# A change to a kernel

A Trainium2 kernel in Tile for eight cores. Each change is traced through the code before it is run; then its result is given, and at the end why.

## The inputs

From the reference program:

~~~python
kernel_name = 'mk_adaln_d1_jaxref_r8_c98aa2'
~~~

The reference program's inputs, by name, type and shape, before any split over the cores:

~~~text
L0_attn_x: bfloat16 [2, 2048, 128]
L0_attn_a_param: bfloat16 [128]
L0_attn_w_in: bfloat16 [8, 16, 16]
L0_attn_w_a: bfloat16 [8, 16, 16]
L0_ffn_rw1: bfloat16 [128, 512]
L0_ffn_rb1: bfloat16 [512]
L0_ffn_rw2: bfloat16 [512, 8]
L0_ffn_rb2: bfloat16 [8]
L0_ffn_w1: bfloat16 [8, 128, 512]
L0_ffn_b1: bfloat16 [8, 512]
L0_ffn_w2: bfloat16 [8, 512, 128]
L0_ffn_b2: bfloat16 [8, 128]
L0_c: bfloat16 [2, 128]
L0_wmod: bfloat16 [128, 768]
~~~

## The kernel

This version passes the check below. Lines that stand in the diff are not repeated here, as marked.

~~~python
import numpy as np
import concourse.bass as bass
from concourse import mybir
from concourse.libnrt import (
    PhysicalAddress,
    get_dma_mask_from_physical,
    logical_to_physical_core_id,
# ... lines 8 to 19 stand in the diff
NCH = 8
def input_shard_spec():
    return {
        "L0_attn_x": ("core_a", ("core_b", "hbm"), None),
        "L0_c": ("core_a", None),
# ... lines 25 to 325 stand in the diff
~~~

## The check

Each version is built for the chip and then run in the instruction-level simulator with its race detector on. The run must end, and the outputs must be finite and agree with the reference within bounds. A version can fail by a data race, a semaphore race, a deadlock, NaN or inf, wrong values, a read of memory that it has not written, or a refusal by the build. The simulator fills memory that was never written with NaN and refuses most reads of bytes that still belong to an earlier tile. Tile gives a tile its slot at its first write; tiles of one tag take their slots in the order in which the code first writes them, while other ready work may be reordered; a deadlock over slots is found when the kernel is built.

## Change 1, to the kernel above

~~~diff
--- before.py
+++ after.py
@@ -8,12 +8,14 @@
 )
 F32 = mybir.dt.float32
 BF16 = mybir.dt.bfloat16
+U32 = mybir.dt.uint32
 ALU = mybir.AluOpType
 ACT = mybir.ActivationFunctionType
 ET = mybir.EngineType
 P = 128
 NJ = 4
 T = 512
+H = 256
 NE = 8
 HID = 512
 KT = 4
@@ -25,301 +27,369 @@
     }
 def kernel(tc, ins, outs):
     nc = tc.nc
+    V, S, G, PE = nc.vector, nc.scalar, nc.gpsimd, nc.tensor
     out = outs[0]
     x_d = ins["L0_attn_x"]
-    sel_np = np.zeros((8, 16, 6), np.float32)
+    sel_np = np.zeros((8, 8, 3), np.float32)
     for c in range(8):
         for s in range(3):
             r = c - 3 + s
             if r >= c - c % 4:
-                sel_np[c, 2 * r, s] = 1.0
-                sel_np[c, 2 * r + 1, 3 + s] = 1.0
+                sel_np[c, r, s] = 1.0
     sel_d = nc.inline_tensor(sel_np, name="carry_sel")
     with (
         tc.sbuf_pool(name="const", bufs=1) as cp,
         tc.sbuf_pool(name="work", bufs=3) as wp,
-        tc.psum_pool(name="pmisc", bufs=2) as pm,
-        tc.psum_pool(name="pup", bufs=3) as pu,
+        tc.psum_pool(name="pmisc", bufs=1) as pm,
+        tc.psum_pool(name="pup", bufs=2) as pu,
         tc.psum_pool(name="py", bufs=2) as py,
         tc.psum_pool(name="px", bufs=1) as px,
+        tc.manual_schedule(engines={ET.DVE, ET.Activation, ET.Pool, ET.PE, ET.SP}),
     ):
-        x_sb = cp.tile([P, NJ, P], BF16, name="x_sb")
+        def ct(shape, dt, name):
+            return cp.tile(shape, dt, name=name)
+        x_sb = ct([P, NJ, P], BF16, "x_sb")
         nc.sync.dma_start(out=x_sb[:], in_=x_d[0].rearrange("(p j) d -> p j d", j=NJ))
-        wcat = cp.tile([P, 2, 16], BF16, name="wcat")
+        c_sb = ct([P, 1], BF16, "c_sb")
+        S.dma_start(out=c_sb[:], in_=ins["L0_c"][:, :].rearrange("o d -> d o"))
+        wcat = ct([P, 2, 16], BF16, "wcat")
         nc.sync.dma_start(out=wcat[:, 0, :], in_=ins["L0_attn_w_a"][:, :, :].rearrange("h d e -> (h d) e"))
+        ap_sb = ct([P, 1], BF16, "ap_sb")
+        S.dma_start(out=ap_sb[:], in_=ins["L0_attn_a_param"][:].rearrange("(d o) -> d o", o=1))
         nc.sync.dma_start(out=wcat[:, 1, :], in_=ins["L0_attn_w_in"][:, :, :].rearrange("h d e -> (h d) e"))
-        c_sb = cp.tile([P, 1], BF16, name="c_sb")
-        nc.scalar.dma_start(out=c_sb[:], in_=ins["L0_c"][:, :].rearrange("o d -> d o"))
-        ap_sb = cp.tile([P, 1], BF16, name="ap_sb")
-        nc.scalar.dma_start(out=ap_sb[:], in_=ins["L0_attn_a_param"][:].rearrange("(d o) -> d o", o=1))
-        wmod = cp.tile([P, 6 * P], BF16, name="wmod")
-        nc.scalar.dma_start(out=wmod[:], in_=ins["L0_wmod"][:, :])
-        rw1 = cp.tile([P, HID], BF16, name="rw1")
-        nc.sync.dma_start(out=rw1[:], in_=ins["L0_ffn_rw1"][:, :])
-        w1 = cp.tile([P, NE, HID], BF16, name="w1")
-        w2 = cp.tile([P, NE, KT, P], BF16, name="w2")
+        wmod = ct([P, 6 * P], BF16, "wmod")
+        S.dma_start(out=wmod[:], in_=ins["L0_wmod"][:, :])
+        S.preload_act_table_set("natural_log_exp_and_others")
+        w1 = ct([P, NE, HID], BF16, "w1")
+        w2 = ct([P, NE, KT, P], BF16, "w2")
+        b1 = ct([1, NE, HID], BF16, "b1")
+        nc.sync.dma_start(out=b1[:], in_=ins["L0_ffn_b1"][:, :].rearrange("(o e) h -> o e h", o=1))
         for h in range(2):
             es = slice(4 * h, 4 * h + 4)
             nc.sync.dma_start(out=w1[:, es, :], in_=ins["L0_ffn_w1"][es].rearrange("e d h -> d e h"))
-            nc.sync.dma_start(out=w2[:, es, :, :], in_=ins["L0_ffn_w2"][es].rearrange("e (p k) d -> p e k d", k=KT))
-        rb1 = cp.tile([P, KT], BF16, name="rb1")
-        nc.gpsimd.dma_start(out=rb1[:], in_=ins["L0_ffn_rb1"][:].rearrange("(p k) -> p k", k=KT))
-        b1 = cp.tile([P, NE, KT], BF16, name="b1")
-        nc.gpsimd.dma_start(out=b1[:], in_=ins["L0_ffn_b1"][:, :].rearrange("e (p k) -> p e k", k=KT))
-        rw2 = cp.tile([P, KT, NE], BF16, name="rw2")
-        nc.gpsimd.dma_start(out=rw2[:], in_=ins["L0_ffn_rw2"][:, :].rearrange("(p k) e -> p k e", k=KT))
-        rb2 = cp.tile([1, NE], BF16, name="rb2")
-        nc.gpsimd.dma_start(out=rb2[:], in_=ins["L0_ffn_rb2"][:].rearrange("(o e) -> o e", o=1))
-        b2 = cp.tile([NE, P], BF16, name="b2")
-        nc.gpsimd.dma_start(out=b2[:], in_=ins["L0_ffn_b2"][:, :])
-        sel = cp.tile([16, 6], F32, name="sel")
+        sel = ct([8, 3], F32, "sel")
         pid = nc.sync.partition_id()
         nc.sync.dma_start(out=sel[:], in_=sel_d[bass.ds(pid, 1), :, :].rearrange("o r s -> (o r) s"))
-        ones = cp.tile([P, P], BF16, name="ones")
-        nc.vector.memset(ones[:], 1.0)
-        ident = cp.tile([P, P], BF16, name="ident")
-        nc.gpsimd.affine_select(ident[:], ones[:], pattern=[[-1, P]], compare_op=ALU.is_equal, fill=0.0, base=0, channel_multiplier=1)
-        identf = cp.tile([P, P], F32, name="identf")
-        nc.gpsimd.tensor_copy(identf[:], ident[:])
-        hm0 = cp.tile([P, NCH], BF16, name="hm0")
-        nc.gpsimd.affine_select(hm0[:], ones[:, 0:NCH], pattern=[[-16, NCH]], compare_op=ALU.is_ge, fill=0.0, base=0, channel_multiplier=1)
-        hm = cp.tile([P, NCH], BF16, name="hm")
-        nc.gpsimd.affine_select(hm[:], hm0[:], pattern=[[16, NCH]], compare_op=ALU.is_ge, fill=0.0, base=15, channel_multiplier=-1)
-        iot = cp.tile([P, NE], F32, name="iot")
-        nc.gpsimd.iota(iot[:], pattern=[[1, NE]], base=0, channel_multiplier=0, allow_small_or_imprecise_dtypes=True)
-        iotu = cp.tile([P, NE], mybir.dt.uint32, name="iotu")
-        nc.gpsimd.iota(iotu[:], pattern=[[1, NE]], base=0, channel_multiplier=0)
-        bd = cp.tile([P, 2, NCH, 16], BF16, name="bd")
-        for g in range(2):
-            nc.vector.tensor_tensor(
-                bd[:, g], wcat[:, g, :].unsqueeze(1).to_broadcast([P, NCH, 16]),
-                hm[:].unsqueeze(2).to_broadcast([P, NCH, 16]), ALU.mult)
-        nc.scalar.preload_act_table_set("natural_log_exp_and_others")
-        spe = cp.tile([P, 4], F32, name="spe")
-        nc.vector.scalar_tensor_tensor(spe[:, 0:1], ap_sb[:], -1.0, ap_sb[:], ALU.mult, ALU.min)
-        nc.scalar.activation(spe[:, 1:2], spe[:, 0:1], ACT.Exp)
-        nc.scalar.activation(spe[:, 2:3], spe[:, 1:2], ACT.Ln, bias=1.0)
-        nc.vector.scalar_tensor_tensor(spe[:, 3:4], ap_sb[:], 0.0, spe[:, 2:3], ALU.max, ALU.add)
-        m8 = cp.tile([P, 1], F32, name="m8")
-        nc.vector.tensor_scalar(m8[:], spe[:, 3:4], -8.0, None, ALU.mult)
-        m16 = cp.tile([P, 1], F32, name="m16")
-        nc.vector.tensor_scalar(m16[:], spe[:, 3:4], -16.0, None, ALU.mult)
-        eps = cp.tile([P, 1], F32, name="eps")
-        nc.vector.memset(eps[:], 1e-5)
-        onep = cp.tile([P, 1], F32, name="onep")
-        nc.vector.memset(onep[:], 1.0 + 2.0 ** -23)
-        sc = cp.tile([P, 3], F32, name="sc")
-        nc.scalar.activation(sc[:, 0:1], c_sb[:], ACT.Exp, scale=-1.0)
-        nc.vector.tensor_scalar(sc[:, 1:2], sc[:, 0:1], 1.0, None, ALU.add)
-        nc.vector.reciprocal(sc[:, 1:2], sc[:, 1:2])
-        nc.vector.tensor_tensor(sc[:, 2:3], sc[:, 1:2], c_sb[:], ALU.mult)
-        schl = cp.tile([P, 2], BF16, name="schl")
-        nc.vector.tensor_copy(schl[:, 0:1], sc[:, 2:3])
-        nc.vector.tensor_tensor(schl[:, 1:2], sc[:, 2:3], schl[:, 0:1], ALU.subtract)
+        nc.sync.dma_start(out=w2[:, 0:4], in_=ins["L0_ffn_w2"][0:4].rearrange("e (p k) d -> p e k d", k=KT))
+        rw1 = ct([P, HID], BF16, "rw1")
+        nc.sync.dma_start(out=rw1[:], in_=ins["L0_ffn_rw1"][:, :])
+        rb1 = ct([P, KT], BF16, "rb1")
+        nc.sync.dma_start(out=rb1[:], in_=ins["L0_ffn_rb1"][:].rearrange("(p k) -> p k", k=KT))
+        rw2 = ct([P, KT, NE], BF16, "rw2")
+        nc.sync.dma_start(out=rw2[:], in_=ins["L0_ffn_rw2"][:, :].rearrange("(p k) e -> p k e", k=KT))
+        rb2 = ct([1, NE], BF16, "rb2")
+        nc.sync.dma_start(out=rb2[:], in_=ins["L0_ffn_rb2"][:].rearrange("(o e) -> o e", o=1))
+        b2 = ct([NE, P], BF16, "b2")
+        nc.sync.dma_start(out=b2[:], in_=ins["L0_ffn_b2"][:, :])
+        nc.sync.dma_start(out=w2[:, 4:8], in_=ins["L0_ffn_w2"][4:8].rearrange("e (p k) d -> p e k d", k=KT))
+        ones = ct([P, P], BF16, "ones")
+        G.memset(ones[:], 1.0)
+        ident = ct([P, P], BF16, "ident")
+        G.affine_select(ident[:], ones[:], pattern=[[-1, P]], compare_op=ALU.is_equal, fill=0.0, base=0, channel_multiplier=1)
+        hm0 = ct([P, NCH], BF16, "hm0")
+        G.affine_select(hm0[:], ones[:, 0:NCH], pattern=[[-16, NCH]], compare_op=ALU.is_ge, fill=0.0, base=0, channel_multiplier=1)
+        hm = ct([P, NCH], BF16, "hm")
+        G.affine_select(hm[:], hm0[:], pattern=[[16, NCH]], compare_op=ALU.is_ge, fill=0.0, base=15, channel_multiplier=-1)
+        identf = ct([P, P], F32, "identf")
+        G.tensor_copy(identf[:], ident[:])
+        am = ct([P, P], BF16, "am")
+        G.affine_select(am[:], ident[:], pattern=[[0, P]], compare_op=ALU.is_ge, fill=-1.0, base=126, channel_multiplier=-1)
+        last = ct([1, P], BF16, "last")
+        G.memset(last[:], 0.0)
+        G.memset(last[:, P - 1:P], 1.0)
+        iot = ct([P, NE], F32, "iot")
+        G.iota(iot[:], pattern=[[1, NE]], base=0, channel_multiplier=0, allow_small_or_imprecise_dtypes=True)
+        eps = ct([P, 1], F32, "eps")
+        V.memset(eps[:], 1e-5)
+        quart = ct([P, 1], F32, "quart")
+        V.memset(quart[:], 0.25 * (1.0 + 2.0 ** -22))
+        xhs = [ct([P, H], BF16, "xh%d" % h) for h in range(2)]
+        for h in range(2):
+            V.memset(xhs[h][:], 1.0)
+        sc = ct([P, 3], F32, "sc")
+        S.activation(sc[:, 0:1], c_sb[:], ACT.Exp, scale=-1.0)
+        V.tensor_scalar(sc[:, 1:2], sc[:, 0:1], 1.0, None, ALU.add)
+        V.reciprocal(sc[:, 1:2], sc[:, 1:2])
+        V.tensor_tensor(sc[:, 2:3], sc[:, 1:2], c_sb[:], ALU.mult)
+        schl = ct([P, 2], BF16, "schl")
+        V.tensor_copy(schl[:, 0:1], sc[:, 2:3])
+        V.tensor_tensor(schl[:, 1:2], sc[:, 2:3], schl[:, 0:1], ALU.subtract)
+        st = ct([P, NJ, 6], F32, "st")
+        mv = ct([P, NJ, 2], F32, "mv")
+        rs = ct([P, NJ], F32, "rs")
+        for j in range(NJ):
+            V.bn_stats(st[:, j, :], x_sb[:, j, :])
+        for j in range(NJ):
+            V.bn_aggr(mv[:, j, :], st[:, j, :])
+        S.activation(rs[:], mv[:, :, 1], ACT.Ln, bias=eps[:])
+        S.activation(rs[:], rs[:], ACT.Exp, scale=-0.5)
+        spe = ct([P, 6], F32, "spe")
+        V.scalar_tensor_tensor(spe[:, 0:1], ap_sb[:], -1.0, ap_sb[:], ALU.mult, ALU.min)
+        S.activation(spe[:, 1:2], spe[:, 0:1], ACT.Exp)
+        S.activation(spe[:, 2:3], spe[:, 1:2], ACT.Ln, bias=1.0)
+        S.preload_act_table_set("exp_and_others")
         pmod = pm.tile([P, 6 + P], F32, name="pmod", tag="misc")
         for m in range(6):
             for s in range(2):
-                nc.tensor.matmul(pmod[:, m:m + 1], lhsT=wmod[:, m * P:(m + 1) * P], rhs=schl[:, s:s + 1], start=s == 0, stop=s == 1)
+                PE.matmul(pmod[:, m:m + 1], lhsT=wmod[:, m * P:(m + 1) * P], rhs=schl[:, s:s + 1], start=s == 0, stop=s == 1)
         for s in range(2):
-            nc.tensor.matmul(pmod[:, 6:6 + P], lhsT=schl[:, s:s + 1].to_broadcast([P, P]), rhs=wmod[:, 5 * P:6 * P], start=s == 0, stop=s == 1)
-        mod = cp.tile([P, 6], F32, name="mod")
-        nc.vector.tensor_copy(mod[:], pmod[:, 0:6])
-        modp = cp.tile([P, 6], F32, name="modp")
-        nc.vector.tensor_scalar(modp[:], mod[:], 1.0, None, ALU.add)
+            PE.matmul(pmod[:, 6:6 + P], lhsT=schl[:, s:s + 1].to_broadcast([P, P]), rhs=wmod[:, 5 * P:6 * P], start=s == 0, stop=s == 1)
+        xn = ct([P, NJ, P], BF16, "xn")
+        for j in range(NJ):
+            V.tensor_scalar(xn[:, j, :], x_sb[:, j, :], mv[:, j, 0:1], rs[:, j:j + 1], ALU.subtract, ALU.mult)
+        pxt = pu.tile([P, P, NJ], F32, name="pxt", tag="up")
+        for j in range(NJ):
+            PE.matmul(pxt[:, :, j], lhsT=xn[:, j, :], rhs=ident[:], start=True, stop=True)
+        mod = ct([P, 6], F32, "mod")
+        V.tensor_copy(mod[:], pmod[:, 0:6])
+        modp = ct([P, 6], F32, "modp")
+        V.tensor_scalar(modp[:], pmod[:, 0:6], 1.0, None, ALU.add)
+        bd = ct([P, 2, NCH, 16], BF16, "bd")
+        for g in range(2):
+            V.tensor_tensor(
+                bd[:, g], wcat[:, g, :].unsqueeze(1).to_broadcast([P, NCH, 16]),
+                hm[:].unsqueeze(2).to_broadcast([P, NCH, 16]), ALU.mult)
+        hT = ct([P, T], BF16, "hT")
+        pxf = pxt[:].rearrange("d p j -> d (p j)")
+        V.tensor_scalar(hT[:, 0:H], pxf[:, 0:H], modp[:, 1:2], mod[:, 0:1], ALU.mult, ALU.add)
+        S.activation(hT[:, H:T], pxf[:, H:T], ACT.Identity, scale=modp[:, 1:2], bias=mod[:, 0:1])
+        pg = pu.tile([P, 2, T], F32, name="pg", tag="up")
+        for g in range(2):
+            for h in range(2):
+                hs = slice(h * H, h * H + H)
+                PE.matmul(pg[:, g, hs], lhsT=bd[:, g].rearrange("p a b -> p (a b)"), rhs=hT[:, hs], start=True, stop=True, skip_group_check=True)
+        V.scalar_tensor_tensor(spe[:, 3:4], ap_sb[:], 0.0, spe[:, 2:3], ALU.max, ALU.add)
+        V.tensor_scalar(spe[:, 4:5], spe[:, 3:4], -4.0, None, ALU.mult)
+        V.tensor_scalar(spe[:, 5:6], spe[:, 3:4], -4.0 * T, None, ALU.mult)
         def clamp_gate(dst, src, shape, nm):
-            sg = cp.tile(shape, F32, name="sg_" + nm)
-            mg = cp.tile(shape, F32, name="mg_" + nm)
-            nc.vector.tensor_scalar(sg[:], src, 0.0, 2.0, ALU.is_ge, ALU.mult)
-            nc.vector.tensor_scalar(mg[:], src, -1.0, None, ALU.mult)
-            nc.vector.scalar_tensor_tensor(mg[:], mg[:], 0.25, src, ALU.max, ALU.max)
-            nc.vector.scalar_tensor_tensor(dst, sg[:], -1.0, mg[:], ALU.add, ALU.mult)
-        ga = cp.tile([P, 1], F32, name="ga")
+            sg = ct(shape, F32, "sg_" + nm)
+            mg = ct(shape, F32, "mg_" + nm)
+            V.tensor_scalar(sg[:], src, 0.0, 2.0, ALU.is_ge, ALU.mult)
+            V.tensor_scalar(mg[:], src, -1.0, None, ALU.mult)
+            V.scalar_tensor_tensor(mg[:], mg[:], 0.25, src, ALU.max, ALU.max)
+            V.scalar_tensor_tensor(dst, sg[:], -1.0, mg[:], ALU.add, ALU.mult)
+        ga = ct([P, 1], F32, "ga")
         clamp_gate(ga[:], mod[:, 2:3], [P, 1], "a")
-        gb = cp.tile([P, P], F32, name="gb")
+        gb = ct([P, P], BF16, "gb")
+        ta = ct([P, T], F32, "ta")
+        sta = ct([P, 1], F32, "sta")
+        S.activation(ta[:], pg[:, 0, :], ACT.Tanh, scale=0.5, accum_out=sta[:])
+        av = ct([P, T], F32, "av")
+        S.activation(av[:], ta[:], ACT.Exp, scale=spe[:, 4:5], bias=spe[:, 4:5])
+        tx = ct([P, T], F32, "tx")
+        S.activation(tx[:], pg[:, 1, :], ACT.Tanh, scale=0.5)
+        at = ct([P, 1], F32, "at")
+        S.activation(at[:], sta[:], ACT.Exp, scale=spe[:, 4:5], bias=spe[:, 5:6])
+        S.preload_act_table_set("sqrt_and_others")
+        a2 = ct([P, T], F32, "a2")
+        u = ct([P, T], F32, "u")
+        om = ct([P, T], F32, "om")
+        bv = ct([P, T], F32, "bv")
+        yl = ct([P, T], F32, "yl")
+        V.tensor_tensor(a2[:], av[:], av[:], ALU.mult)
+        V.scalar_tensor_tensor(u[:], tx[:], 1.0, hT[:], ALU.add, ALU.mult)
         clamp_gate(gb[:], pmod[:, 6:6 + P], [P, P], "b")
-        gbb = cp.tile([P, P], BF16, name="gbb")
-        nc.vector.tensor_copy(gbb[:], gb[:])
-        w2g = cp.tile([P, NE, KT, P], BF16, name="w2g")
-        for e in range(NE):
-            nc.gpsimd.tensor_tensor(w2g[:, e], w2[:, e], gbb[:].unsqueeze(1).to_broadcast([P, KT, P]), ALU.mult)
-        b2g = cp.tile([NE, P], BF16, name="b2g")
-        nc.vector.tensor_tensor(b2g[:], b2[:], gb[0:NE, :], ALU.mult)
-        def layernorm(dst, src, nm):
-            st = cp.tile([P, NJ, 6], F32, name="st_" + nm)
-            mv = cp.tile([P, NJ, 2], F32, name="mv_" + nm)
-            rs = cp.tile([P, NJ], F32, name="rs_" + nm)
-            for j in range(NJ):
-                nc.vector.bn_stats(st[:, j, :], src[:, j, :])
-            for j in range(NJ):
-                nc.vector.bn_aggr(mv[:, j, :], st[:, j, :])
-            nc.scalar.activation(rs[:], mv[:, :, 1], ACT.Ln, bias=eps[:])
-            nc.scalar.activation(rs[:], rs[:], ACT.Exp, scale=-0.5)
-            for j in range(NJ):
-                nc.vector.tensor_scalar(dst[:, j, :], src[:, j, :], mv[:, j, 0:1], rs[:, j:j + 1], ALU.subtract, ALU.mult)
-        xn = cp.tile([P, NJ, P], BF16, name="xn")
-        layernorm(xn, x_sb, "a")
-        pxt = pm.tile([P, P, NJ], F32, name="pxt", tag="misc")
-        for j in range(NJ):
-            nc.tensor.matmul(pxt[:, :, j], lhsT=xn[:, j, :], rhs=ident[:], start=True, stop=True)
-        hT = cp.tile([P, T], BF16, name="hT")
-        nc.vector.tensor_scalar(hT[:], pxt[:].rearrange("d p j -> d (p j)"), modp[:, 1:2], mod[:, 0:1], ALU.mult, ALU.add)
-        pga = pu.tile([P, T], F32, name="pga", tag="up")
-        nc.tensor.matmul(pga[:], lhsT=bd[:, 0].rearrange("p a b -> p (a b)"), rhs=hT[:], start=True, stop=True)
-        pgx = pu.tile([P, T], F32, name="pgx", tag="up")
-        nc.tensor.matmul(pgx[:], lhsT=bd[:, 1].rearrange("p a b -> p (a b)"), rhs=hT[:], start=True, stop=True)
-        ea = cp.tile([P, T], F32, name="ea")
-        nc.scalar.activation(ea[:], pga[:], ACT.Exp, scale=-1.0)
-        ex = cp.tile([P, T], F32, name="ex")
-        nc.scalar.activation(ex[:], pgx[:], ACT.Exp, scale=-1.0)
-        la = cp.tile([P, T], F32, name="la")
-        sla = cp.tile([P, 1], F32, name="sla")
-        nc.vector.tensor_scalar(ea[:], ea[:], 1.0, None, ALU.add)
-        nc.vector.reciprocal(la[:], ea[:])
-        u = cp.tile([P, T], F32, name="u")
-        nc.vector.tensor_scalar(ex[:], ex[:], 1.0, None, ALU.add)
-        nc.vector.reciprocal(ex[:], ex[:])
-        nc.vector.scalar_tensor_tensor(u[:], ex[:], ga[:], hT[:], ALU.mult, ALU.mult)
-        om = cp.tile([P, T], F32, name="om")
-        nc.scalar.activation(om[:], la[:], ACT.Exp, scale=m16[:])
-        nc.scalar.activation(om[:], om[:], ACT.Ln, scale=-1.0, bias=onep[:])
-        nc.scalar.activation(om[:], om[:], ACT.Exp, scale=0.5)
-        av = cp.tile([P, T], F32, name="av")
-        nc.scalar.activation(av[:], la[:], ACT.Exp, scale=m8[:])
-        ab = cp.tile([P, 2], F32, name="ab")
-        bv = cp.tile([P, T], F32, name="bv")
-        nc.vector.tensor_tensor(bv[:], u[:], om[:], ALU.mult)
-        yl = cp.tile([P, T], F32, name="yl")
-        nc.vector.tensor_tensor_scan(yl[:], av[:], bv[:], 0.0, ALU.mult, ALU.add)
-        acum = cp.tile([P, T], F32, name="acum")
-        nc.vector.tensor_tensor_scan(acum[:], av[:], av[:], 1.0, ALU.mult, ALU.bypass)
-        nc.vector.tensor_copy(ab[:, 1:2], yl[:, T - 1:T])
-        nc.vector.tensor_copy(ab[:, 0:1], acum[:, T - 1:T])
-        pab = pm.tile([2, P], F32, name="pab", tag="misc")
-        nc.tensor.matmul(pab[:], lhsT=ab[:], rhs=identf[:], start=True, stop=True)
-        abT = cp.tile([2, P], F32, name="abT")
-        nc.vector.tensor_copy(abT[:], pab[:])
-        recv = cp.tile([16, P], F32, name="recv")
+        amod = ct([P, P], BF16, "amod")
+        V.tensor_scalar(amod[:], am[:], modp[:, 4:5], None, ALU.mult)
+        V.tensor_copy(amod[:, P - 1:P], mod[:, 3:4])
+        for h in range(2):
+            hs = slice(h * H, h * H + H)
+            S.activation(om[:, hs], a2[:, hs], ACT.Sqrt, scale=-0.25, bias=quart[:])
+        for h in range(2):
+            hs = slice(h * H, h * H + H)
+            V.scalar_tensor_tensor(bv[:, hs], u[:, hs], ga[:], om[:, hs], ALU.mult, ALU.mult)
+            V.tensor_tensor_scan(yl[:, hs], av[:, hs], bv[:, hs], 0.0 if h == 0 else yl[:, H - 1:H], ALU.mult, ALU.add)
+        pab = pm.tile([1, 2, P], F32, name="pab", tag="misc")
+        PE.matmul(pab[:, 0, :], lhsT=at[:], rhs=identf[:], start=True, stop=True)
+        PE.matmul(pab[:, 1, :], lhsT=yl[:, T - 1:T], rhs=identf[:], start=True, stop=True)
+        abT = ct([1, 2 * P], F32, "abT")
+        V.tensor_copy(abT[:], pab[:].rearrange("o a d -> o (a d)"))
+        w2g = ct([P, NE, KT, P], BF16, "w2g")
+        def scale_w2(eng, e):
+            eng.tensor_tensor(w2g[:, e], w2[:, e], gb[:].unsqueeze(1).to_broadcast([P, KT, P]), ALU.mult)
+        scale_w2(G, 0)
+        recv = ct([8, 2 * P], F32, "recv")
         with tc.collective(replica_groups=[list(range(8))], shared_outs=[recv[:]], sems=1) as cc:
-            (rs,) = cc.sems
-            inc = cc.remote_dma_broadcast_einops(recv[:], abT[:], remote_sem=rs, repeat="R p f -> S (R p) f")
-            cc.wait_inc(rs, inc, acquire=[recv[:]])
-        acb = cp.tile([P, T], BF16, name="acb")
-        nc.gpsimd.tensor_copy(acb[:], acum[:])
-        ylb = cp.tile([P, T], BF16, name="ylb")
-        nc.scalar.copy(ylb[:], yl[:])
+            (rsm,) = cc.sems
+            inc = cc.remote_dma_broadcast_einops(recv[:], abT[:], remote_sem=rsm, repeat="R p f -> S (R p) f")
+            cc.wait_inc(rsm, inc, acquire=[recv[:]])
+        wf = ct([P, NE, HID], BF16, "wf")
+        def fold_mm(pr):
+            pf = pu.tile([P, 2, HID], F32, name="pf", tag="up")
+            for i in range(2):
+                e = 2 * pr + i
+                PE.matmul(pf[:, i, :], lhsT=amod[:], rhs=w1[:, e, :], start=True, stop=False)
+                PE.matmul(pf[:, i, :], lhsT=last[:], rhs=b1[:, e, :], start=False, stop=True)
+            return pf
         x1 = px.tile([P, NJ, P], F32, name="x1")
-        for j in range(NJ):
-            nc.tensor.matmul(x1[:, j, :], lhsT=ident[:], rhs=x_sb[:, j, :], start=j == 0, stop=False, skip_group_check=True)
-            nc.tensor.matmul(x1[:, j, :], lhsT=ylb[:].rearrange("d (p j) -> d j p", j=NJ)[:, j, :], rhs=ident[:], start=False, stop=False, skip_group_check=True)
-        pc = pm.tile([P, 6], F32, name="pc", tag="misc")
-        nc.tensor.matmul(pc[:], lhsT=recv[:], rhs=sel[:], start=True, stop=True)
-        cab = cp.tile([P, 6], F32, name="cab")
-        nc.vector.tensor_copy(cab[:], pc[:])
-        cs = cp.tile([P, 3], F32, name="cs")
-        nc.vector.tensor_tensor_scan(cs[:], cab[:, 0:3], cab[:, 3:6], 0.0, ALU.mult, ALU.add)
-        dg = cp.tile([P, P], BF16, name="dg")
-        nc.vector.tensor_scalar(dg[:], ident[:], cs[:, 2:3], None, ALU.mult)
-        for j in range(NJ):
-            nc.tensor.matmul(x1[:, j, :], lhsT=acb[:].rearrange("d (p j) -> d j p", j=NJ)[:, j, :], rhs=dg[:], start=False, stop=True, skip_group_check=True)
-        xn2 = cp.tile([P, NJ, P], BF16, name="xn2")
-        layernorm(xn2, x1, "b")
-        ph2 = pm.tile([P, NJ, P], F32, name="ph2", tag="misc")
-        for j in range(NJ):
-            nc.tensor.matmul(ph2[:, j, :], lhsT=xn2[:, j, :], rhs=ident[:], start=True, stop=True)
-        h2 = cp.tile([P, T], BF16, name="h2")
-        nc.vector.tensor_scalar(h2[:], ph2[:].rearrange("d j p -> d (j p)"), modp[:, 4:5], mod[:, 3:4], ALU.mult, ALU.add)
-        rb1f = cp.tile([P, KT], F32, name="rb1f")
-        nc.gpsimd.tensor_copy(rb1f[:], rb1[:])
-        b1f = cp.tile([P, NE, KT], F32, name="b1f")
-        nc.gpsimd.tensor_copy(b1f[:], b1[:])
-        r1 = cp.tile([P, KT, T], BF16, name="r1")
+        ylb = ct([P, T], BF16, "ylb")
+        acb = ct([P, T], BF16, "acb")
+        for pr in range(2):
+            pf = fold_mm(pr)
+            S.copy(wf[:, 2 * pr:2 * pr + 2, :], pf[:])
+        S.copy(ylb[:], yl[:])
+        V.tensor_tensor_scan(acb[:], av[:], av[:], 1.0, ALU.mult, ALU.bypass)
+        pf = fold_mm(2)
+        S.copy(wf[:, 4:6, :], pf[:])
+        for j in range(NJ):
+            PE.matmul(x1[:, j, :], lhsT=ident[:], rhs=x_sb[:, j, :], start=j == 0, stop=False, skip_group_check=True)
+            PE.matmul(x1[:, j, :], lhsT=ylb[:].rearrange("d (p j) -> d j p", j=NJ)[:, j, :], rhs=ident[:], start=False, stop=False, skip_group_check=True)
+        pf = fold_mm(3)
+        V.tensor_copy(wf[:, 6:8, :], pf[:])
+        S.preload_act_table_set("silu_and_others")
+        pc = pm.tile([P, 2, 3], F32, name="pc", tag="misc")
+        for g in range(2):
+            PE.matmul(pc[:, g, :], lhsT=recv[:, g * P:(g + 1) * P], rhs=sel[:], start=True, stop=True)
+        cab = ct([P, 2, 3], F32, "cab")
+        V.tensor_copy(cab[:], pc[:])
+        cs = ct([P, 3], F32, "cs")
+        V.tensor_tensor_scan(cs[:], cab[:, 0, :], cab[:, 1, :], 0.0, ALU.mult, ALU.add)
+        dg = ct([P, P], BF16, "dg")
+        V.tensor_scalar(dg[:], ident[:], cs[:, 2:3], None, ALU.mult)
+        for j in range(NJ):
+            PE.matmul(x1[:, j, :], lhsT=acb[:].rearrange("d (p j) -> d j p", j=NJ)[:, j, :], rhs=dg[:], start=False, stop=True, skip_group_check=True)
+        st2 = ct([P, NJ, 6], F32, "st2")
+        mv2 = ct([P, NJ, 2], F32, "mv2")
+        rs2 = ct([P, NJ], F32, "rs2")
+        xn2 = ct([P, NJ, P], BF16, "xn2")
+        h2 = [ct([P, H], BF16, "h2_%d" % h) for h in range(2)]
+        for h in range(2):
+            js = range(2 * h, 2 * h + 2)
+            for j in js:
+                V.bn_stats(st2[:, j, :], x1[:, j, :])
+            for j in js:
+                V.bn_aggr(mv2[:, j, :], st2[:, j, :])
+            sl = slice(2 * h, 2 * h + 2)
+            G.tensor_scalar(rs2[:, sl], mv2[:, sl, 1], 1e-5, -0.5, ALU.add, ALU.pow)
+        for h in range(2):
+            ph = py.tile([P, 2, P], F32, name="ph", tag="yy")
+            for jj in range(2):
+                j = 2 * h + jj
+                V.tensor_scalar(xn2[:, j, :], x1[:, j, :], mv2[:, j, 0:1], rs2[:, j:j + 1], ALU.subtract, ALU.mult)
+                PE.matmul(ph[:, jj, :], lhsT=xn2[:, j, :], rhs=ident[:], start=True, stop=True)
+            phf = ph[:].rearrange("d j p -> d (j p)")
+            V.tensor_scalar(h2[h][:], phf, modp[:, 4:5], mod[:, 3:4], ALU.mult, ALU.add)
+            S.copy(xhs[h][0:P - 1, :], phf[0:P - 1, :])
+        rb1f = ct([P, KT], F32, "rb1f")
+        G.tensor_copy(rb1f[:], rb1[:])
+        for e in range(1, NE):
+            scale_w2(G, e)
+        b2g = ct([NE, P], BF16, "b2g")
+        V.tensor_tensor(b2g[:], b2[:], gb[0:NE, :], ALU.mult)
         rw1v = rw1[:].rearrange("d (p k) -> d k p", k=KT)
-        for k in range(KT):
-            pr = pu.tile([P, T], F32, name="pr", tag="up")
-            nc.tensor.matmul(pr[:], lhsT=rw1v[:, k, :], rhs=h2[:], start=True, stop=True)
-            nc.scalar.activation(r1[:, k, :], pr[:], ACT.Silu, bias=rb1f[:, k:k + 1])
-        w1v = w1[:].rearrange("d e (p k) -> d e k p", k=KT)
-        def up(e):
-            hh = wp.tile([P, KT, T], BF16, name="hh")
+        wfv = wf[:].rearrange("d e (p k) -> d e k p", k=KT)
+        def router_up(h):
+            pz = pu.tile([P, KT, H], F32, name="pz", tag="up")
             for k in range(KT):
-                pz = pu.tile([P, T], F32, name="pz", tag="up")
-                nc.tensor.matmul(pz[:], lhsT=w1v[:, e, k, :], rhs=h2[:], start=True, stop=True)
-                nc.scalar.activation(hh[:, k, :], pz[:], ACT.Silu, bias=b1f[:, e, k:k + 1])
+                PE.matmul(pz[:, k, :], lhsT=rw1v[:, k, :], rhs=h2[h][:], start=k % 2 == 0, stop=True, skip_group_check=True)
+            r1 = wp.tile([P, KT, H], BF16, name="r1", tag="hh")
+            for k in range(KT):
+                S.activation(r1[:, k, :], pz[:, k, :], ACT.Silu, bias=rb1f[:, k:k + 1])
+            return r1
+        def up(h, e):
+            pz = pu.tile([P, KT, H], F32, name="pz", tag="up")
+            for k in range(KT):
+                PE.matmul(pz[:, k, :], lhsT=wfv[:, e, k, :], rhs=xhs[h][:], start=k % 2 == 0, stop=True, skip_group_check=True)
+            hh = wp.tile([P, KT, H], BF16, name="hh", tag="hh")
+            S.activation(hh[:], pz[:], ACT.Silu)
             return hh
-        def down(e, hh):
-            yy = py.tile([P, NJ, P], F32, name="yy")
+        wes = [None, None]
+        accs = [None, None]
+        def route(h, r1):
+            n = "_%d" % h
+            plg = pm.tile([P, 2, NE], F32, name="plg", tag="misc")
+            for j in range(2):
+                for k in range(KT):
+                    PE.matmul(plg[:, j, :], lhsT=r1[:, k, j * P:(j + 1) * P], rhs=rw2[:, k, :], start=k == 0, stop=False)
+                PE.matmul(plg[:, j, :], lhsT=ones[0:1, :], rhs=rb2[:], start=False, stop=True)
+            lg = ct([P, 2, NE], F32, "lg" + n)
+            V.tensor_copy(lg[:], plg[:])
+            mx = ct([P, 2, 8], F32, "mx" + n)
+            mi = ct([P, 2, 8], U32, "mi" + n)
+            for j in range(2):
+                V.max(mx[:, j, :], lg[:, j, :])
+                V.max_index(mi[:, j, :], mx[:, j, :], lg[:, j, :])
+            dl = ct([P, 2], F32, "dl" + n)
+            V.tensor_tensor(dl[:], mx[:, :, 0], mx[:, :, 1], ALU.subtract)
+            th = ct([P, 2], F32, "th" + n)
+            S.activation(th[:], dl[:], ACT.Tanh, scale=0.5)
+            mif = ct([P, 2, 2], F32, "mif" + n)
+            V.tensor_copy(mif[:], mi[:, :, 0:2].rearrange("p j s -> p s j"))
+            pr2 = ct([P, 2, 2], F32, "pr2" + n)
+            V.tensor_scalar(pr2[:, 0, :], th[:], 0.5, 0.5, ALU.mult, ALU.add)
+            V.tensor_scalar(pr2[:, 1, :], th[:], -0.5, 0.5, ALU.mult, ALU.add)
+            qs = []
+            for s in range(2):
+                q = ct([P, 2, NE], F32, "weq%d%s" % (s, n))
+                V.tensor_tensor(q[:], iot[:].unsqueeze(1).to_broadcast([P, 2, NE]), mif[:, s, :].unsqueeze(2).to_broadcast([P, 2, NE]), ALU.is_equal)
+                V.tensor_tensor(q[:], q[:], pr2[:, s, :].unsqueeze(2).to_broadcast([P, 2, NE]), ALU.mult)
+                qs.append(q)
+            we = ct([P, 2, NE], F32, "we" + n)
+            V.tensor_tensor(we[:], qs[0][:], qs[1][:], ALU.add)
+            web = ct([P, 2, NE], BF16, "web" + n)
+            V.tensor_copy(web[:], we[:])
+            wes[h] = we
+            return web
+        def bias2(h, web):
+            n = "_%d" % h
+            pwt = pm.tile([NE, 2, P], F32, name="pwt", tag="misc")
+            for j in range(2):
+                PE.matmul(pwt[:, j, :], lhsT=web[:, j, :], rhs=ident[:], start=True, stop=True)
+            wet = ct([NE, 2, P], BF16, "wet" + n)
+            V.tensor_copy(wet[:], pwt[:])
+            for j in range(2):
+                PE.matmul(x1[:, 2 * h + j, :], lhsT=wet[:, j, :], rhs=b2g[:], start=False, stop=True, skip_group_check=True)
+            acc = ct([P, 2, P], F32, "acc" + n)
+            V.tensor_copy(acc[:], x1[:, 2 * h:2 * h + 2, :])
+            accs[h] = acc
+        res = [ct([P, 2, P], BF16, "res%d" % h) for h in range(2)]
+        def down(h, e, hh):
+            yy = py.tile([P, 2, P], F32, name="yy", tag="yy")
             for k in range(KT):
-                for j in range(NJ):
-                    nc.tensor.matmul(yy[:, j, :], lhsT=hh[:, k, j * P:(j + 1) * P], rhs=w2g[:, e, k, :], start=k == 0 and j == 0, stop=k == KT - 1, skip_group_check=True)
-            return yy
-        hh0 = up(0)
-        plg = pm.tile([P, NJ, NE], F32, name="plg", tag="misc")
-        for j in range(NJ):
-            for k in range(KT):
-                nc.tensor.matmul(plg[:, j, :], lhsT=r1[:, k, j * P:(j + 1) * P], rhs=rw2[:, k, :], start=k == 0, stop=False)
-            nc.tensor.matmul(plg[:, j, :], lhsT=ones[0:1, :], rhs=rb2[:], start=False, stop=True)
-        lg = cp.tile([P, NJ, NE], F32, name="lg")
-        nc.vector.tensor_copy(lg[:], plg[:])
-        mx = cp.tile([P, NJ, 8], F32, name="mx")
-        mi = cp.tile([P, NJ, 8], mybir.dt.uint32, name="mi")
-        for j in range(NJ):
-            nc.vector.max(mx[:, j, :], lg[:, j, :])
-            nc.vector.max_index(mi[:, j, :], mx[:, j, :], lg[:, j, :])
-        dl = cp.tile([P, NJ], F32, name="dl")
-        nc.vector.tensor_tensor(dl[:], mx[:, :, 0], mx[:, :, 1], ALU.subtract)
-        th = cp.tile([P, NJ], F32, name="th")
-        nc.scalar.activation(th[:], dl[:], ACT.Tanh, scale=0.5)
-        pr2 = cp.tile([P, 2, NJ], F32, name="pr2")
-        nc.vector.tensor_scalar(pr2[:, 0, :], th[:], 0.5, 0.5, ALU.mult, ALU.add)
-        nc.vector.tensor_scalar(pr2[:, 1, :], th[:], -0.5, 0.5, ALU.mult, ALU.add)
-        mif = cp.tile([P, 2, NJ], F32, name="mif")
-        nc.vector.tensor_copy(mif[:], mi[:, :, 0:2].rearrange("p j s -> p s j"))
-        wes = []
-        for s in range(2):
-            q = cp.tile([P, NJ, NE], F32, name="weq%d" % s)
-            nc.vector.tensor_tensor(q[:], iot[:].unsqueeze(1).to_broadcast([P, NJ, NE]), mif[:, s, :].unsqueeze(2).to_broadcast([P, NJ, NE]), ALU.is_equal)
-            nc.vector.tensor_tensor(q[:], q[:], pr2[:, s, :].unsqueeze(2).to_broadcast([P, NJ, NE]), ALU.mult)
-            wes.append(q)
-        we = cp.tile([P, NJ, NE], F32, name="we")
-        nc.vector.tensor_tensor(we[:], wes[0][:], wes[1][:], ALU.add)
-        web = cp.tile([P, NJ, NE], BF16, name="web")
-        nc.vector.tensor_copy(web[:], we[:])
-        pwt = pm.tile([NE, NJ, P], F32, name="pwt", tag="misc")
-        for j in range(NJ):
-            nc.tensor.matmul(pwt[:, j, :], lhsT=web[:, j, :], rhs=ident[:], start=True, stop=True)
-        wet = cp.tile([NE, NJ, P], BF16, name="wet")
-        nc.vector.tensor_copy(wet[:], pwt[:])
-        for j in range(NJ):
-            nc.tensor.matmul(x1[:, j, :], lhsT=wet[:, j, :], rhs=b2g[:], start=False, stop=True, skip_group_check=True)
-        acc = cp.tile([P, NJ, P], F32, name="acc")
-        nc.vector.tensor_copy(acc[:], x1[:])
-        res = cp.tile([P, NJ, P], BF16, name="res")
-        hh = hh0
-        for e in range(NE):
-            nxt = up(e + 1) if e + 1 < NE else None
-            yy = down(e, hh)
-            for j in range(NJ):
-                dst = res if e == NE - 1 else acc
-                nc.vector.scalar_tensor_tensor(dst[:, j, :], yy[:, j, :], we[:, j, e:e + 1], acc[:, j, :], ALU.mult, ALU.add)
-            hh = nxt
-        gat = cp.tile([P, 7, T], BF16, name="gat")
-        with tc.collective(replica_groups=[list(range(8))], shared_outs=[gat[:]], sems=1) as cc:
-            (gs,) = cc.sems
-            for arm in tc.SwitchCoreId([ET.Pool]):
-                r = arm.logical % 8
-                if r == 0:
-                    cc.wait_entry_barrier(synchronizes=[gat[:]])
-                    n = 0
-                    for s in range(1, 8):
-                        src = logical_to_physical_core_id(arm.logical + s, arm.node_id_4, trn_type="TRN2")
-                        n += bin(get_dma_mask_from_physical(src, arm.pa.phys)).count("1")
-                    cc.wait_inc(gs, n, acquire=[gat[:]])
-                else:
-                    dstp = logical_to_physical_core_id(arm.logical - r, arm.node_id_4, trn_type="TRN2")
-                    pa = PhysicalAddress.from_phys(dstp, node_id=arm.node_id_4)
-                    cc.remote_dma(
-                        gat[:, r - 1, :], res[:].rearrange("p j d -> p (j d)"), remote_sem=gs, pid=pa.pnc, routing_id=pa.rid,
-                        dma_engine_mask=get_dma_mask_from_physical(arm.pa.phys, dstp))
-        ov = out[:, :, :].rearrange("b (q p j) d -> p (b q) (j d)", p=P, j=NJ)
-        nc.sync.dma_start(out=ov[:, 0, :], in_=res[:].rearrange("p j d -> p (j d)"))
-        nc.sync.dma_start(out=ov[:, 1:8, :], in_=gat[:], cond=pid < 1)
+                for j in range(2):
+                    PE.matmul(yy[:, j, :], lhsT=hh[:, k, j * P:(j + 1) * P], rhs=w2g[:, e, k, :], start=k == 0 and j == 0, stop=k == KT - 1, skip_group_check=True)
+            for j in range(2):
+                dst = res[h] if e == NE - 1 else accs[h]
+                V.scalar_tensor_tensor(dst[:, j, :], yy[:, j, :], wes[h][:, j, e:e + 1], accs[h][:, j, :], ALU.mult, ALU.add)
+        ov = out[:, :, :].rearrange("b (q p j) d -> p (b q) j d", p=P, j=NJ)
+        def gather(h):
+            gat = ct([P, 7, 2, P], BF16, "gat%d" % h)
+            with tc.collective(replica_groups=[list(range(8))], shared_outs=[gat[:]], sems=1) as cc:
+                (gs,) = cc.sems
+                for arm in tc.SwitchCoreId([ET.Pool]):
+                    r = arm.logical % 8
+                    if r == 0:
+                        cc.wait_entry_barrier(synchronizes=[gat[:]])
+                        n = 0
+                        for s in range(1, 8):
+                            src = logical_to_physical_core_id(arm.logical + s, arm.node_id_4, trn_type="TRN2")
+                            n += bin(get_dma_mask_from_physical(src, arm.pa.phys)).count("1")
+                        cc.wait_inc(gs, n, acquire=[gat[:]])
+                    else:
+                        dstp = logical_to_physical_core_id(arm.logical - r, arm.node_id_4, trn_type="TRN2")
+                        pa = PhysicalAddress.from_phys(dstp, node_id=arm.node_id_4)
+                        cc.remote_dma(
+                            gat[:, r - 1].rearrange("p j d -> p (j d)"), res[h][:].rearrange("p j d -> p (j d)"), remote_sem=gs, pid=pa.pnc, routing_id=pa.rid,
+                            dma_engine_mask=get_dma_mask_from_physical(arm.pa.phys, dstp))
+            js = slice(2 * h, 2 * h + 2)
+            nc.sync.dma_start(out=ov[:, 0, js, :], in_=res[h][:])
+            nc.sync.dma_start(out=ov[:, 1:8, js, :], in_=gat[:], cond=pid < 1)
+        items = [(0, -1)] + [(0, e) for e in range(4)] + [(1, -1)] + [(0, e) for e in range(4, 8)] + [(1, e) for e in range(8)]
+        def issue(it):
+            return router_up(it[0]) if it[1] < 0 else up(*it)
+        def retire(it, t):
+            if it[1] < 0:
+                return route(it[0], t)
+            down(it[0], it[1], t)
+            if it[1] == NE - 1:
+                gather(it[0])
+        web = {}
+        prev = issue(items[0])
+        for i, it in enumerate(items):
+            nxt = issue(items[i + 1]) if i + 1 < len(items) else None
+            for hh_ in [h_ for h_ in web]:
+                bias2(hh_, web.pop(hh_))
+            w = retire(it, prev)
+            if w is not None:
+                web[it[0]] = w
+            prev = nxt
~~~

### Trace

1. Hunks in order.
 - Setup: `U32`, `H = 256`, engine aliases; `sel_np` becomes (8,8,3).
 - Pools: `pmisc` 2→1 buffer, `pup` 3→2; `tc.manual_schedule` added for five engines; `ct` wrapper.
 - Loads reordered; `b1` becomes [1,8,512]; most small weights move to the SP queue.
 - Constants `am`, `last`, `quart`, `xhs`.
 - Gates by `Tanh`, `om` by `Sqrt`, total decay `at` by `accum_out`; scan in halves.
 - Carry exchange as one row of 256 into `recv` [8,256].
 - `w1` folded with the modulation into `wf`; `xhs` replaces `h2` for the experts.
 - Token halves, `items` pipeline, two gathers, output in halves.

2. Does PSUM fit? Tag "misc": pmod is 134·4 = 536 B and pwt 1024 B, so one bank × 1. Tag "up": pg, pf and pz are 4096 B, two banks × 2 = 4. Tag "yy": 1024 B, one bank × 2 = 2. x1 is 2048 B, one bank. The sum is 8 of 8 banks, which fits exactly.

3. Does `ct` collapse all tiles onto one slot, as `cp.tile` there is assigned to no variable? The passing code kept both `q = cp.tile(..., name="weq%d" % s)` live in a bufs=1 pool under one variable, so the explicit name separates slots. The new names (`weq%d%s`, `xh%d`, `gat%d`) are distinct. Closed.

4. Can the single "misc" slot lock up in fixed program order? pmod's last reader is `clamp_gate(gb[:], pmod[:, 6:6 + P]...)`, written before the first pab matmul. pab is read by `V.tensor_copy(abT...)` before pc; pc is read into `cab` before plg; plg is read into `lg` before pwt; pwt is read into `wet` before the next plg. Each release precedes the next first write in code order.

5. Tag "up" with two slots: pxt takes slot 0, pg slot 1. pf 0 needs pxt's two readers (the halves of hT), which stand earlier; pf 1 needs the pg tanh reads, also earlier. Thereafter every pf or pz is drained by a Scalar or Vector read in the same call or directly after. Tag "hh" has 3 slots with at most prev and nxt live. No cycle is seen.

6. The pipeline by hand. i=0: `up(0,0)` issued, then `route(0)` sets `wes[0]` and web[0]. i=1: `up(0,1)`, then `bias2(0)` sets `accs[0]`, then `down(0,0)`. i=5 is (1,-1): `up(0,4)`, then `route(1)`. i=6: `bias2(1)` sets `accs[1]`, then `down(0,4)`. i=9 retires (0,7) and calls `gather(0)`. i=17 has nxt None, retires (1,7), `gather(1)`. Nothing is used as None.

7. Do the written bits hold in pz? [P,4,256] F32 gives k=0,1 to one bank and k=2,3 to the next; `start=k % 2 == 0`. The Trainium skill's PSUM page states that a first matmul clears the bits of its whole bank, and that a later one without the flag overwrites where they are clear. So k=1 and k=3 overwrite. For yy, only k=0, j=0 starts; j=1 at k=0 overwrites and later k add. For pg and pab a second start clears bits, not the first half's data, and nothing accumulates there. x1 starts once, at j=0; the later carry and bias matmuls find the bits set and add.

8. Bank conflicts: pxf is read by Vector (first half) and Scalar (second half) in the same bank. Tile serializes two engines in one bank within a tensor. `bias2(0)` writes x1[:,0:2] after all norm reads of x1, which precede the pipeline in code order; its copy into `acc` follows.

9. Is the fold algebra right? `am` keeps ident where 126−p ≥ 0 and fills row 127 with −1. After multiplying by `modp[:, 4:5]`, column m<127 gives modp_m·w1[m] − modp_127·w1[127]. Column 127 is replaced by `mod[:, 3:4]`, giving the shift product, and `last` adds b1 there. `xhs` holds 127 normalized rows plus a row of ones. A normalized row sums to zero, so x_127 = −Σ others and the result is the original projection plus bias. bf16 rounding makes the sum not exactly zero, an error of the same order as ordinary operand rounding. Row 127 is written by `V.memset(xhs[h][:], 1.0)`, and `S.copy(xhs[h][0:P - 1, :]...)` leaves it. Hidden order: `wfv` splits "(p k)" like the old `w1v`, and w2 also uses "(p k)".

10. Decay: sigmoid(x) = (1+tanh(x/2))/2, so −8·sp·sigmoid = −4·sp·tanh − 4·sp, matching `spe[:, 4:5]` as scale and bias. The product over 512 steps is exp(−4sp·Σtanh − 4·512·sp), matching `spe[:, 5:6]`. `om` = ½√(1−a²) and u = (1+tanh)·h, so the two halves multiply correctly with ga. NaN under the root? a ≤ 1, and `quart` exceeds 0.25, so the argument stays positive. In code order V writes `spe[:, 3:6]` before S reads them.

11. Scan halves: h=1 starts from `yl[:, H - 1:H]`, a Vector read after a Vector write. The Trainium skill warns that such a read can be stale between consecutive ops without a semaphore, but Tile tracks the dependency. `acb` now receives a scan directly in bf16; this narrows the output, whereas the skill has VectorE computing in fp32 internally. Whether a builder check objects to it is not shown.

12. Carry: `recv` row r holds a in columns 0:128 and y in 128:256; `sel` is [8,3]. pc[:, g, s] selects core c−3+s of the same group of four. Core 5: r = 2, 3, 4, only r=4 is kept; the earlier zeros give state 0, then y4. Core 4 gets zeros. The einops repeat with p=1 gives 8 rows, equal to `recv`.

13. Operands: `G.tensor_scalar(... ALU.add, ALU.pow)` reads and writes SBUF only; w2g scaling on Pool is SBUF only. b2g uses `gb[0:NE]`, and all rows of gb are equal because lhsT was broadcast. The one-row matmul uses `last` and `b1`, both on partition 0. Pool `pow` is the operation with least support in the printed text.

14. Gathers: each half has its own `gat%d`, its own collective and its own wait of n increments. Core 0 waits on the entry barrier before counting; senders read `res[h]` after expert 7. Pool work in code order before `gather(0)` is complete weight scaling, so a wait there blocks nothing that cores need to send. Output slices `js` cover j 0:2 and 2:4 of all eight shards. Semaphore reuse across collectives is not printed.

15. No certain fault is met. The riskiest accesses are the second gather under manual scheduling, closed by its separate tile and entry barrier, and the constant row of `xhs`, closed by the early memset. Residual doubt lies with the Pool power operation and the bf16 scan. The forecast is a pass.

Verdict before the run: it passes the check (chance of passing: 77 in 100).

### Result

The version was refused by the build.

~~~text
AssertionError: tensor_scalar on nc.gpsimd: op0=add and op1=pow must each be one of bypass, add, subtract, mult, max, min, is_equal, is_gt, is_ge, is_le, is_lt, the Pool engine's TENSOR_SCALAR op set (neuron-cc: NCC_IXCG966 "Instruction engine check failed (Pool)"; a bit-vector op pair is a Vector-engine-only form there, NCC_IBIR766). not_equal and the bit-vector ops run on nc.vector.tensor_scalar; divide, pow, mod and abs_max on neither engine's tensor_scalar
~~~

## Trying a fix

The message refuses a Pool `tensor_scalar` with op0=add and op1=pow, and adds that pow is in neither engine's `tensor_scalar`. The only printed line with that pair is `G.tensor_scalar(rs2[:, sl], mv2[:, sl, 1], 1e-5, -0.5, ALU.add, ALU.pow)`, which change 1 put in place of the second norm's Ln and Exp. Steps 13 and 15 doubted the power but passed it. A repair must supply 1/sqrt(var + 1e-5) from supported operations; moving the line to `V` would be refused too. ScalarE `Sqrt` with `bias=eps[:]`, then `V.reciprocal`, uses the table set already preloaded for `om`. The silu preload therefore moves behind the two roots. No other printed line uses pow.

~~~diff
--- before.py
+++ after.py
@@ -237,5 +237,4 @@
         pf = fold_mm(3)
         V.tensor_copy(wf[:, 6:8, :], pf[:])
-        S.preload_act_table_set("silu_and_others")
         pc = pm.tile([P, 2, 3], F32, name="pc", tag="misc")
         for g in range(2):
@@ -261,6 +260,8 @@
                 V.bn_aggr(mv2[:, j, :], st2[:, j, :])
             sl = slice(2 * h, 2 * h + 2)
-            G.tensor_scalar(rs2[:, sl], mv2[:, sl, 1], 1e-5, -0.5, ALU.add, ALU.pow)
-        for h in range(2):
+            S.activation(rs2[:, sl], mv2[:, sl, 1], ACT.Sqrt, bias=eps[:])
+        S.preload_act_table_set("silu_and_others")
+        for h in range(2):
+            V.reciprocal(rs2[:, 2 * h:2 * h + 2], rs2[:, 2 * h:2 * h + 2])
             ph = py.tile([P, 2, P], F32, name="ph", tag="yy")
             for jj in range(2):
~~~

`Sqrt` with a per-partition bias and the in-place `V.reciprocal` both stand elsewhere in the kernel, so the refused pair is gone. `eps` is set early, and variance plus 1e-5 stays positive. Each reciprocal follows its root and precedes its readers, so no cycle and no new tile arise. The refusal may have hidden others: the bf16 scan, the later collectives under manual scheduling, or the folded weights' accuracy. These weigh more than the patch. Chance of passing: 70 in 100.

The patched version failed with a semaphore race.

~~~text
concourse.bass_interp.WorkerRaceCondition: Worker process crashed during simulation: 2 (exit code 1), 5 (exit code 1), 6 (exit code 1)
Worker 2 raised bass_rust.SemaphoreRace: core 4 (I-1379) increments semaphore 255:monotonic_255 from 34 to 36 and is ordered neither after Pool (I-669)'s wait for it >= 32 nor after core 3 (I-660) (incremented it to 18), core 0 (I-660) (incremented it to 20), core 2 (I-660) (incremented it to 22), core 6 (I-660) (incremented it to 24), core 7 (I-660) (incremented it to 26), core 5 (I-660) (incremented it to 28), core 4 (I-660) (incremented it to 30), core 1 (I-660) (incremented it to 32), which that wait counted: on hardware it may land first and be what that wait saw instead.
(The other workers' errors are in this exception's `raised`, and on stderr.)
~~~

### A second try, on top of the first

The pow fault is gone; the run now shows a race it hid. Semaphore 255 likely counts entry signals: eight cores adding 2 each make 16 per collective. The carry likely takes it to 16 and `gather(0)` (I-660) to 32; I-1379, raising it from 34 to 36, is then a signal of `gather(1)`. Core 4's signal follows neither the Pool wait for 32 (I-669) nor the increments up to 32 that it counted, so it may stand in for one. `gather(it[0])` per half opens this third round; the carry brings data from every core to every core, whereas `gather(0)` sends only to core 0. A repair can supply such an order, or drop the round. One gather of both halves after expert 7 needs two rounds, as in the passing kernel. Half-wise compute and local stores stay.

~~~diff
--- before.py
+++ after.py
@@ -344,5 +344,6 @@
             V.tensor_copy(acc[:], x1[:, 2 * h:2 * h + 2, :])
             accs[h] = acc
-        res = [ct([P, 2, P], BF16, "res%d" % h) for h in range(2)]
+        res_all = ct([P, NJ, P], BF16, "res_all")
+        res = [res_all[:, 2 * h:2 * h + 2, :] for h in range(2)]
         def down(h, e, hh):
             yy = py.tile([P, 2, P], F32, name="yy", tag="yy")
@@ -354,6 +355,6 @@
                 V.scalar_tensor_tensor(dst[:, j, :], yy[:, j, :], wes[h][:, j, e:e + 1], accs[h][:, j, :], ALU.mult, ALU.add)
         ov = out[:, :, :].rearrange("b (q p j) d -> p (b q) j d", p=P, j=NJ)
-        def gather(h):
-            gat = ct([P, 7, 2, P], BF16, "gat%d" % h)
+        def gather():
+            gat = ct([P, 7, NJ, P], BF16, "gat")
             with tc.collective(replica_groups=[list(range(8))], shared_outs=[gat[:]], sems=1) as cc:
                 (gs,) = cc.sems
@@ -371,9 +372,7 @@
                         pa = PhysicalAddress.from_phys(dstp, node_id=arm.node_id_4)
                         cc.remote_dma(
-                            gat[:, r - 1].rearrange("p j d -> p (j d)"), res[h][:].rearrange("p j d -> p (j d)"), remote_sem=gs, pid=pa.pnc, routing_id=pa.rid,
+                            gat[:, r - 1].rearrange("p j d -> p (j d)"), res_all[:].rearrange("p j d -> p (j d)"), remote_sem=gs, pid=pa.pnc, routing_id=pa.rid,
                             dma_engine_mask=get_dma_mask_from_physical(arm.pa.phys, dstp))
-            js = slice(2 * h, 2 * h + 2)
-            nc.sync.dma_start(out=ov[:, 0, js, :], in_=res[h][:])
-            nc.sync.dma_start(out=ov[:, 1:8, js, :], in_=gat[:], cond=pid < 1)
+            nc.sync.dma_start(out=ov[:, 1:8, :, :], in_=gat[:], cond=pid < 1)
         items = [(0, -1)] + [(0, e) for e in range(4)] + [(1, -1)] + [(0, e) for e in range(4, 8)] + [(1, e) for e in range(8)]
         def issue(it):
@@ -384,5 +383,8 @@
             down(it[0], it[1], t)
             if it[1] == NE - 1:
-                gather(it[0])
+                h = it[0]
+                nc.sync.dma_start(out=ov[:, 0, 2 * h:2 * h + 2, :], in_=res[h])
+                if h == 1:
+                    gather()
         web = {}
         prev = issue(items[0])
~~~

Only the carry and one gather remain, the sequence of the passing kernel, so no third round of entry signals can overtake the wait for 32. The send again moves one row of 512 values per partition, and the count n stays. New are the half views of `res_all`, written and stored separately, and a four-dimensional output. `gat` takes the space of the two old tiles. Accuracy of the folded weights is still untested and weighs most. Chance of passing: 80 in 100.

The patched version passed the check.

The run confirms that the root on ScalarE and a single gather pass the check; the patched version was not run on a chip. The two patches together cure both faults, but the second gives up the separate first-half gather, so any overlap of that exchange with the second half's experts is lost. That I-660 and I-1379 belong to the gathers remains an inference.

## Why change 1 failed

The rule for the refusal comes from the builder's message: both operations of a Pool `tensor_scalar` must lie in the list that it prints. Before the change, ScalarE formed the inverse root by `ACT.Ln` and `ACT.Exp`, so these lines asked nothing of Pool.

The race has its own rule. An increment that a wait did not count is safe if it is ordered after that wait, or after the increments that the wait counted. Otherwise it may land first and be taken for one of them. A separate destination tile orders no such signals. Before the change the only later round was the gather that follows the carry. The carry's data reaches every core from every core, which can supply that order where a core's next signals follow its arrival. What the signals themselves wait for is not printed, so this part is inferred from the versions that passed. A gather received by one core supplies none between the others.

On a chip. The build refuses this version, so no program exists and nothing reaches a chip.

The trace in hindsight. Step 13 quoted the faulty call, `G.tensor_scalar(... ALU.add, ALU.pow)`, and tested it only for memory: both operands in SBUF. It then called `pow` "the operation with least support in the printed text" and left it open; step 15 listed it as residual doubt and still forecast a pass. That Pool's `tensor_scalar` has `pow` was assumed.

What the printed code did show: the passing kernel's Pool engine did `affine_select`, `iota`, `tensor_copy` and a `mult` `tensor_tensor`. The power was new on that engine. The exact list is in the message.

Step 14 left open "Semaphore reuse across collectives", and step 15 held the second gather "closed by its separate tile and entry barrier". The run after the first try shows that it was not closed: the tile keeps the data apart, while the reported signals share one semaphore.

Step 14 also gave a wrong reason when it argued that the gather's wait on Pool "blocks nothing that cores need to send" because the weight scaling stands before it. By default `cc.wait_inc` executes nothing and holds no engine, inside a Switch arm too; this core's later reads and writes of `gat` wait for the count. That slip has no part in the refusal.

Step 2's eight banks recount correctly: 1 + 4 + 2 + 1. Step 11's open question is answered: the patched version keeps the bf16 scan and passes.

To carry over. When a change moves arithmetic to the Pool engine, check each `ALU` operation against the set which that instruction form accepts there, not only whether the operands lie in SBUF. In particular, `pow` is refused in `tensor_scalar` on both the Pool and the Vector engine. When a change splits one collective into two, also check that each core's later signals are ordered after every other core's earlier wait on the same semaphore, or after the increments which that wait counted; a tile of its own orders neither.
